# Zero test of the weights' low halves: one ScalarE pass per pair of weight jobs, read as 32-bit words, on a new slot schedule

A Trainium2 kernel in raw Bass, reviewed for correctness before it was run.

## The reference

~~~python
import numpy as np
import jax
import jax.numpy as jnp
def _softmax(x, axis=-1):
    return jax.nn.softmax(x, axis=axis)
def _gelu(x):
    return jax.nn.gelu(x, approximate=True)
def _silu(x):
    return jax.nn.silu(x)
def _sigmoid(x):
    return jax.nn.sigmoid(x)
def _layernorm(x, axis=-1, eps=1e-05):
    m = jnp.mean(x, axis=axis, keepdims=True)
    v = jnp.var(x, axis=axis, keepdims=True)
    return (x - m) / jnp.sqrt(v + eps)
def _scatter_add(tgt, idx, src, axis=0):
    return tgt.at[idx].add(src)
def _segment_sum(src, seg, n):
    return jax.ops.segment_sum(src, seg, n)
kernel_name = 'mk_sandwich_d1_jaxref_r8_27681c'
def setup_inputs(seed: int=0):
    np.random.seed(seed)
    _w = jnp.asarray
    def _L0_attn_setup():
        import jax, jax.numpy as jnp
        import numpy as np
        BLOCK = 32
        NUM_HEADS = 16
        HEAD_DIM = 128
        FP4_GRID = jnp.array([0.0, 0.5, 1.0, 1.5, 2.0, 3.0, 4.0, 6.0], dtype=jnp.float32)
        def quantize_to_mxfp4(w, block_size=BLOCK):
            D, F = w.shape
            blocks = w.reshape(D // block_size, block_size, F)
            amax = jnp.max(jnp.abs(blocks), axis=1)
            e = jnp.floor(jnp.log2(jnp.maximum(amax, 1e-12) / 6.0))
            scale = jnp.exp2(e)
            v = blocks / scale[:, None, :]
            idx = jnp.argmin(jnp.abs(jnp.abs(v)[..., None] - FP4_GRID), axis=-1)
            codes = jnp.sign(v) * FP4_GRID[idx]
            return (codes.reshape(D, F).astype(jnp.float32), scale.astype(jnp.float32))
        def _mxfp4_matmul(x, codes, scales, block_size=BLOCK):
            w = codes * jnp.repeat(scales, block_size, axis=0)
            return x @ w
        key = jax.random.key(seed)
        ks = jax.random.split(key, 9)
        B, S, D = (2, 256, 256)
        feat = NUM_HEADS * HEAD_DIM
        x = jax.random.normal(ks[0], (B, S, D), dtype=jnp.float32)
        def make_w(k, din, dout):
            w = jax.random.normal(k, (din, dout), dtype=jnp.float32) * (1.0 / np.sqrt(din))
            return quantize_to_mxfp4(w, BLOCK)
        wq_codes, wq_scales = make_w(ks[1], D, feat)
        wk_codes, wk_scales = make_w(ks[2], D, feat)
        wv_codes, wv_scales = make_w(ks[3], D, feat)
        wo_codes, wo_scales = make_w(ks[4], feat, D)
        bq = jnp.zeros((feat,), jnp.float32)
        bk = jnp.zeros((feat,), jnp.float32)
        bv = jnp.zeros((feat,), jnp.float32)
        bo = jnp.zeros((D,), jnp.float32)
        return {'x': x, 'wq_codes': wq_codes, 'wq_scales': wq_scales, 'bq': bq, 'wk_codes': wk_codes, 'wk_scales': wk_scales, 'bk': bk, 'wv_codes': wv_codes, 'wv_scales': wv_scales, 'bv': bv, 'wo_codes': wo_codes, 'wo_scales': wo_scales, 'bo': bo}
    _L0_attn_in = _L0_attn_setup()
    def _L0_ffn_setup():
        import jax, jax.numpy as jnp
        import numpy as np
        TOP_K = 6
        N_GROUP = 8
        TOPK_GROUP = 3
        CAPACITY = 96
        RSF = 1.0
        key = jax.random.key(seed)
        ks = jax.random.split(key, 8)
        B, S, H = (1, 512, 256)
        E, M = (64, 176)
        MS = 352
        sc = 0.02
        return {'hidden_states': jax.random.normal(ks[0], (B, S, H), jnp.float32), 'gate_weight': jax.random.normal(ks[1], (E, H), jnp.float32) * sc, 'Wg': jax.random.normal(ks[2], (E, M, H), jnp.float32) * sc, 'Wu': jax.random.normal(ks[3], (E, M, H), jnp.float32) * sc, 'Wd': jax.random.normal(ks[4], (E, H, M), jnp.float32) * sc, 'Sg': jax.random.normal(ks[5], (MS, H), jnp.float32) * sc, 'Su': jax.random.normal(ks[6], (MS, H), jnp.float32) * sc, 'Sd': jax.random.normal(ks[7], (H, MS), jnp.float32) * sc}
    _L0_ffn_in = _L0_ffn_setup()
    _d = {'L0_attn_x': _L0_attn_in['x'], 'L0_attn_wq_codes': _L0_attn_in['wq_codes'], 'L0_attn_wq_scales': _L0_attn_in['wq_scales'], 'L0_attn_bq': _L0_attn_in['bq'], 'L0_attn_wk_codes': _L0_attn_in['wk_codes'], 'L0_attn_wk_scales': _L0_attn_in['wk_scales'], 'L0_attn_bk': _L0_attn_in['bk'], 'L0_attn_wv_codes': _L0_attn_in['wv_codes'], 'L0_attn_wv_scales': _L0_attn_in['wv_scales'], 'L0_attn_bv': _L0_attn_in['bv'], 'L0_attn_wo_codes': _L0_attn_in['wo_codes'], 'L0_attn_wo_scales': _L0_attn_in['wo_scales'], 'L0_attn_bo': _L0_attn_in['bo'], 'L0_ffn_gate_weight': _L0_ffn_in['gate_weight'], 'L0_ffn_Wg': _L0_ffn_in['Wg'], 'L0_ffn_Wu': _L0_ffn_in['Wu'], 'L0_ffn_Wd': _L0_ffn_in['Wd'], 'L0_ffn_Sg': _L0_ffn_in['Sg'], 'L0_ffn_Su': _L0_ffn_in['Su'], 'L0_ffn_Sd': _L0_ffn_in['Sd']}
    _x0 = _d['L0_attn_x']
    _d['L0_attn_x'] = jax.random.normal(jax.random.fold_in(jax.random.key(seed), 1), (16, 256, 256), dtype=_x0.dtype)
    del _x0
    return _d
def reference(L0_attn_x, L0_attn_wq_codes, L0_attn_wq_scales, L0_attn_bq, L0_attn_wk_codes, L0_attn_wk_scales, L0_attn_bk, L0_attn_wv_codes, L0_attn_wv_scales, L0_attn_bv, L0_attn_wo_codes, L0_attn_wo_scales, L0_attn_bo, L0_ffn_gate_weight, L0_ffn_Wg, L0_ffn_Wu, L0_ffn_Wd, L0_ffn_Sg, L0_ffn_Su, L0_ffn_Sd):
    def _L0_attn_ref(x, wq_codes, wq_scales, bq, wk_codes, wk_scales, bk, wv_codes, wv_scales, bv, wo_codes, wo_scales, bo):
        import jax, jax.numpy as jnp
        import numpy as np
        BLOCK = 32
        NUM_HEADS = 16
        HEAD_DIM = 128
        FP4_GRID = jnp.array([0.0, 0.5, 1.0, 1.5, 2.0, 3.0, 4.0, 6.0], dtype=jnp.float32)
        def quantize_to_mxfp4(w, block_size=BLOCK):
            D, F = w.shape
            blocks = w.reshape(D // block_size, block_size, F)
            amax = jnp.max(jnp.abs(blocks), axis=1)
            e = jnp.floor(jnp.log2(jnp.maximum(amax, 1e-12) / 6.0))
            scale = jnp.exp2(e)
            v = blocks / scale[:, None, :]
            idx = jnp.argmin(jnp.abs(jnp.abs(v)[..., None] - FP4_GRID), axis=-1)
            codes = jnp.sign(v) * FP4_GRID[idx]
            return (codes.reshape(D, F).astype(jnp.float32), scale.astype(jnp.float32))
        def _mxfp4_matmul(x, codes, scales, block_size=BLOCK):
            w = codes * jnp.repeat(scales, block_size, axis=0)
            return x @ w
        B, S, D = x.shape
        q = _mxfp4_matmul(x, wq_codes, wq_scales) + bq
        k = _mxfp4_matmul(x, wk_codes, wk_scales) + bk
        v = _mxfp4_matmul(x, wv_codes, wv_scales) + bv
        q = q.reshape(B, S, NUM_HEADS, HEAD_DIM)
        k = k.reshape(B, S, NUM_HEADS, HEAD_DIM)
        v = v.reshape(B, S, NUM_HEADS, HEAD_DIM)
        scores = jnp.einsum('bqhd,bkhd->bhqk', q, k) / jnp.sqrt(jnp.float32(HEAD_DIM))
        attn = jax.nn.softmax(scores, axis=-1)
        out = jnp.einsum('bhqk,bkhd->bqhd', attn, v).reshape(B, S, NUM_HEADS * HEAD_DIM)
        return _mxfp4_matmul(out, wo_codes, wo_scales) + bo
    def _L0_ffn_ref(hidden_states, gate_weight, Wg, Wu, Wd, Sg, Su, Sd):
        import jax, jax.numpy as jnp
        import numpy as np
        TOP_K = 6
        N_GROUP = 8
        TOPK_GROUP = 3
        CAPACITY = 96
        RSF = 1.0
        B, S, H = hidden_states.shape
        E, M, _ = Wg.shape
        K, NG, TG, C = (TOP_K, N_GROUP, TOPK_GROUP, CAPACITY)
        x = hidden_states.reshape(-1, H)
        T = x.shape[0]
        logits = x.astype(jnp.float32) @ gate_weight.astype(jnp.float32).T
        scores = jax.nn.softmax(logits, axis=-1)
        group_scores = scores.reshape(T, NG, E // NG).max(axis=-1)
        _, gidx = jax.lax.top_k(group_scores, TG)
        gmask = jnp.zeros((T, NG), scores.dtype).at[jnp.arange(T)[:, None], gidx].set(1.0)
        smask = jnp.repeat(gmask, E // NG, axis=1)
        tmp_scores = jnp.where(smask > 0, scores, 0.0)
        topk_w, topk_i = jax.lax.top_k(tmp_scores, K)
        topk_w = topk_w * RSF
        flat = topk_i.reshape(-1)
        oh = jax.nn.one_hot(flat, E, dtype=jnp.int32)
        pos = jnp.sum(jnp.cumsum(oh, axis=0) * oh, axis=-1) - 1
        slot = flat * C + jnp.minimum(pos, C - 1)
        tok = jnp.arange(T * K) // K
        buf = jnp.zeros((E * C, H), x.dtype).at[slot].set(x[tok]).reshape(E, C, H)
        g = jnp.einsum('ech,emh->ecm', buf, Wg)
        u = jnp.einsum('ech,emh->ecm', buf, Wu)
        out = jnp.einsum('ecm,ehm->ech', jax.nn.silu(g) * u, Wd).reshape(E * C, H)
        yk = out[slot].reshape(T, K, H)
        y = jnp.sum(yk * topk_w[..., None].astype(yk.dtype), axis=1)
        shared = jax.nn.silu(x @ Sg.T) * (x @ Su.T) @ Sd.T
        return (y + shared).reshape(B, S, H)
    x = L0_attn_x
    x = x + _layernorm(_L0_attn_ref(_layernorm(x, axis=-1), L0_attn_wq_codes, L0_attn_wq_scales, L0_attn_bq, L0_attn_wk_codes, L0_attn_wk_scales, L0_attn_bk, L0_attn_wv_codes, L0_attn_wv_scales, L0_attn_bv, L0_attn_wo_codes, L0_attn_wo_scales, L0_attn_bo), axis=-1)
    x = x + _layernorm(_L0_ffn_ref(_layernorm(x, axis=-1), L0_ffn_gate_weight, L0_ffn_Wg, L0_ffn_Wu, L0_ffn_Wd, L0_ffn_Sg, L0_ffn_Su, L0_ffn_Sd), axis=-1)
    return x
_drawn_inputs = setup_inputs
def setup_inputs(seed=0):
    import zlib
    import numpy as np
    out = dict(_drawn_inputs(seed))
    spreads = {'L0_attn_bq': (0.0, 0.1),
     'L0_attn_bk': (0.0, 0.1),
     'L0_attn_bv': (0.0, 0.1),
     'L0_attn_bo': (0.0, 0.1)}
    factors = {}
    for name, (base, spread) in spreads.items():
        noise = np.random.default_rng([zlib.crc32(name.encode()), seed]).standard_normal(out[name].shape)
        drawn = base * np.exp(spread * noise) if base else spread * noise
        out[name] = jnp.asarray(drawn.astype(out[name].dtype))
    for name, factor in factors.items():
        out[name] = (out[name] * factor).astype(out[name].dtype)
    return out
~~~

## The kernel before

This version passed the check below.

Parts that the change does not touch are left out, as marked.

~~~python
from contextlib import ExitStack
import concourse.bass as bass
from concourse import mybir
F32 = mybir.dt.float32
F16 = mybir.dt.float16
U32 = mybir.dt.uint32
I32 = mybir.dt.int32
ALU = mybir.AluOpType
ACT = mybir.ActivationFunctionType
AX = mybir.AxisListType.X
NP = 8
NH = 16
NI = NP * NH
NU = 2 * NI
D = 256
E = 64
CAP = 96
NST = 8
W_AT = (0, 0, 1, 2, 2, 3, 4, 5, 5, 6, 7, 7, 8, 9, 11, 12, 13, 13, 13, 14, 15, 16, 16, 17)
W_LEAD = (1, 1, 2)
CHECK_AT = (0, 1, 1, 2, 2, 2, 3, 3, 4, 5, 5, 5, 8, 8, 8, 9, 9, 10, 12, 12, 12, 14, 15, 15, 15, 16, 16, 17, 18, 19, 19,
 19)
FLAG_AT = 19
BRANCH_AT = 24
SCALE = 128.0 ** -0.5
SX, SW, SV, SP_, SO = 4.0, 4.0, 2.0, 64.0, 128.0
SG, SA = 64.0, 64.0
GROUPS = (6, 7, 0, 1, 2, 3, 4, 5)
BATCH = ((0, 1), (2, 3), (4, 5, 6), (7, 8, 9), (10, 11, 12), (13, 14, 15))
MIXED = (9, 11, 13, 15)
PLAIN = [i for i in range(16) if i not in MIXED]
AHEAD = 2
REPEATS = 8
POOL_LAST = ("s0 s1 s2 s3 s4 s5 s6 s7 s8 s9 s10 x0 s11 x1 s12 x2 s13 x3 s14 x4 s15 x5 x6 x7 "
             "x8 x10 x12 x14").split()
DVE_LAST = "b0 b1 b2 b3 b4 v9 b5 v11 v13 v15".split()
EPS = 1e-5
RSQRT_MAGIC = float(0x5F3759DF)
FAR = 1.0e6
ROW = D + E + 1
NRING = 18
LATE = 6
INTO = {2: ("U", 18), 8: ("U", 19), 14: ("U", 20), 20: ("D", 6), 26: ("U", 21), 32: ("U", 22), 38: ("U",
        23), 44: ("D", 7)}
INTO.update({46 + 2 * g: ("W", g) for g in range(8)})
NB = 6
NBZ, BUF_ZERO_AT = CAP * E // 256, 20
NYZ, Y_ZERO_AT = 2 * (2 * NP - LATE), 68
NPT = 3
ORDER = {'pe': ([('S', 0), ('S', -1), ('Q', -2), ('V', -6), ('K', -2), ('PV', 4), ('WO', 6), ('bg', 0)],
        [('PV', 4), ('bg', 0), ('WO', 6)]),
 'act': ([('bg', 0), ('exp', 0), ('bg', 0), ('exp', -1), ('Q', -2)],
         [('bg', 0), ('P', 1), ('V', -5), ('bg', 0), ('P', 0), ('O', 5), ('bg', 0)]),
 'dve': ([('max', 0), ('O', 6), ('max', -1), ('recip', 0), ('bg', 0), ('scale', 0), ('bg', 0)],
         [('recip', 0), ('K', -1), ('bg', 0), ('bg', 0), ('P', 1), ('bg', 0), ('V', -5)]),
 'pool': ([('bg', 0)], [('norm', 0), ('bg', 0), ('lo', 0), ('bg', 0)]),
 'sp': ([('bg', 0), ('T', 1)], [('bg', 0), ('T', 1)])}
PAIRS = ("Q", "K", "V")
def lags(who, name):
    return [lag for part in ORDER[who] for n, lag in part if n == name]
FIRST = {n: max([1] + [(1 - lag) // 2 for who in ORDER for lag in lags(who, n)]) for n in PAIRS}
FIRST["V"] = max(FIRST["V"], 3)
FIRST.update({"O": 0})
WO_LAG = max(lags("pe", "WO"))
TAIL_AT = 2 * ((max(WO_LAG, max(lags("act", "O")), max(lags("dve", "O"))) - 3 + 1) // 2)
def pe_place(slot, name):
    return slot, [n for n, _ in ORDER["pe"][slot % 2]].index(name)
def slot_work(who, u, work):
    order, part = DRAIN.get((who, u), ORDER[who][u % 2]), 0
    for j, (name, lag) in enumerate(order):
        w = u - lag
        if who in PLACE["x"]:
            work["at"](u, j)
        if name in STEPS:
            work[name](lag)
        elif name in FIRST:
            assert w % 2 == 0
            if FIRST[name] <= w // 2 < NI:
                work[name](w // 2)
        elif name == "bg":
            work[name](u, part, sum(n == "bg" for n, _ in order))
            part += 1
        elif 0 <= w < NU:
            work[name](w)
TURN_X = (12, 16)
X_SHIFT = 4
TURN_P = (21, 23)
SHARED_AT = (214, 215, 216, 217)
PE_AT = (24, 32)
STORE_AT = (22, 25)
PROLOGUE = {"act": "wxwwxwxww", "dve": "xxxxxxxxxxxxxxxxxwxwxwwww"}
KEEP_AT = (30, 39)
PLACE = {'x': {'dve': ((1, 2), (2, 3), (2, 4), (3, 2), (5, 1), (5, 2), (5, 4), (6, 2), (6, 5), (6, 6), (7, 2), (8, 3),
               (8, 4), (8, 6), (8, 6), (8, 6), (9, 2), (11, 5), (12, 1)),
       'act': ((9, 3), (9, 5), (9, 6), (10, 1), (11, 1), (11, 2)),
       'pool': ()},
 'p': {'dve': ((6, 3), (6, 4), (7, 2), (7, 4), (8, 3), (8, 4), (9, 4), (9, 4), (10, 1), (10, 2), (10, 4),
# ... lines 98 to 102 left out
               (34, 5), (35, 5), (36, 3), (36, 5), (37, 2)),
       'act': ((11, 6), (12, 0), (12, 0), (12, 1), (17, 2), (17, 3), (18, 2), (19, 0), (19, 5), (20, 3),
               (26, 0)),
       'pool': ((11, 3), (12, 0), (12, 0), (13, 0), (37, 0), (37, 3), (38, 0), (39, 1), (40, 0), (42, 0),
# ... lines 107 to 114 left out
TAIL_ORDER = {'pe': 'U1 U2 U3 U4 D0 U5 U6 U7 c39 U8 c44 U9 D1 U10 c64 U11 D2 U12 U13 U14 c73 U15 D3 U16 U17 D4 D5',
 'dve': 'c6 l0 c7 a1 c10 a2 c12 l1 c15 a3 c17 l2 c20 a4 c26 l3 c29 a5 c36 l4 l5 a6 a7 c43 l6 c47 l7 '
       'a8 c59 a9 c68 l8 l9 c71 a10 l10 a11 c72 a12 l11 a13 c75 l12 l13 a14 a15 l14 l15 a16 a17 l16 '
       'l17',
 'act': 'h0 s1 s2 h1 s3 h2 c19 s4 h3 h4 y0 s5 h5 s6 c37 s7 y1 c41 h6 h7 s8 c48 s9 h8 y2 s10 y3 h9 s11 '
       'h10 s12 y4 h11 h12 s13 s14 s15 h13 y5 h14 h15 s16 y6 y7 s17 h16 h17 y8 y9 y10 y11'}
def tail_work(who, chain, work):
# ... lines 122 to 126 left out
STEPS = ("U", "D", "s", "h", "a", "l", "hi_w", "lo_w")
DRAIN = {
# ... lines 129 to 131 left out
    ("pe", 259): [("PV", 4), ("WO", 7), ("WO", 6), ("bg", 0)],
    ("act", 253): ORDER["act"][1] + [("hi_w", 0), ("hi_w", 1)],
    ("act", 255): [("bg", 0), ("P", 1), ("bg", 0), ("O", 5), ("P", 0), ("s", 0), ("hi_w", 2), ("bg", 0)],
    ("act", 257): [("bg", 0), ("bg", 0), ("O", 5), ("hi_w", 3), ("bg", 0), ("bg", 0), ("bg", 0)],
    ("dve", 254): [("max", 0), ("O", 6), ("max", -1), ("lo_w", 0), ("lo_w", 1), ("recip", 0), ("bg", 0), ("scale", 0),
                   ("bg", 0)],
# ... lines 138 to 140 left out
REST = {(6, 11): 2, (6, 18): 5, (7, 3): 11, (7, 6): 12, (7, 9): 13, (7, 12): 14, (7, 15): 15, (7, 18): 16, (7, 21): 17}
LB_AT = 14
class Chain:
    def __init__(self, sem, plan):
        self.sem, self.plan, self.n = sem, plan, 0
        self.tail, self.tails = None, 0
    def step(self, engine, slot, fn, waits=(), alone=False):
# ... lines 148 to 152 left out
        def run(eng):
# ... lines 154 to 157 left out
            fn(eng).then_inc(self.sem, 1)
        self.plan[engine].setdefault(slot, []).append(run)
        return self.n
    def place(self, engine, fn):
        self.plan[engine].setdefault(self.tail + self.tails, []).append(fn)
        self.tails += 1
def build(nc, x, wc, wsc, wo_c, wo_s, bqkv, bo, gateT, sguT, sdT, ewT, ewd, out):
    ctx = ExitStack()
    with ctx:
        def sb(name, shape, dt=F32):
            return ctx.enter_context(nc.sbuf_tensor(name, shape, dt))
        def sem(name):
            return ctx.enter_context(nc.semaphore(name))
        bank = [ctx.enter_context(nc.psum_tensor(f"bank{i}", [128, 512], F32)) for i in range(8)]
        bS, bV, bO, bACC, bP0, bP1 = bank[0:2], bank[2], bank[3], bank[4:6], bank[6], bank[7]
        Hd = nc.dram_tensor("Hd", [4096, D], F32, kind="Internal").ap()
        Xd = nc.dram_tensor("Xd", [2048, D], F32, kind="Internal").ap()
        BUF = nc.dram_tensor("BUF", [CAP * E, ROW], F32, kind="Internal").ap()
        Y = [nc.dram_tensor(f"Y{i}", [4096, D], F32, kind="Internal").ap() for i in range(2)]
        X = sb("X", [128, 4, 4, D])
        W = sb("W", [128, 4, 2, 4096], F16)
        SCf = sb("SCf", [128, 1408])
        SSf = sb("SSf", [128, 1024])
        XN = sb("XN", [128, 4, D])
        RB = sb("RB", [128, 8192])
        RBh = RB[:, :].bitcast(F16)
        XT = RBh[:, 0:4096].rearrange("p (b l c n) -> p b l c n", b=2, l=2, c=2)
        QK = RB[:, 2048:4096].rearrange("p (b m n) -> p b m n", b=2, m=2)
        V = RBh[:, 8192:16384].rearrange("p (b l t n) -> p b l t n", b=2, l=2, t=4)
        P = sb("P", [128, 2, 512])
        PH = sb("PH", [128, 2, 2, 512], F16)
        PT = sb("PT", [128, 2, 2, 2, 2, 128], F16)
        O = sb("O", [128, 2, 512], F16)
        A = sb("A", [128, 4, D])
        RT = sb("RT", [128, 2, 4, ROW])
        HT = sb("HT", [128, NP, 2, 2, 512], F16)
        SSh = SSf[:, :].bitcast(F16)
        PHB = [PH[:, 0, :, :], PH[:, 1, :, :], SSh[:, 0:1024].rearrange("p (l n) -> p l n", l=2)]
        PTB = [PT[:, 0, :, :, :, :], PT[:, 1, :, :, :, :],
               SSh[:, 1024:2048].rearrange("p (l t c q) -> p l t c q", l=2, t=2, c=2)]
        XH = SCf[:, 0:1024].bitcast(F16).rearrange("p (l c t n) -> p l c t n", l=2, c=2, t=4)
        AH = A[:, :, :].rearrange("p t n -> p (t n)").bitcast(F16).rearrange("p (l c t n) -> p l c t n", l=2, c=2, t=4)
        HTf = HT[:, :, :, :, :].rearrange("p g a b c -> p (g a b c)").bitcast(F32)
        stage = HTf.rearrange("p (k b n) -> p k b n", k=2, b=NST)
        SC_, SS_ = stage[:, 0, :, :], stage[:, 1, :, :]
        W95 = sb("W95", [128, 32, E])
        ident = sb("ident", [128, 128])
        tri = sb("tri", [128, 128], F16)
        ones = sb("ones", [128, 128], F16)
        bo1 = sb("bo1", [128, D])
        unused = sb("unused", [128, 512], F16)
        bqk = sb("bqk", [128, 3, NH])
        gTf = sb("gTf", [128, 2, E])
        gT = sb("gT", [128, 2, 2, E], F16)
        iota64 = sb("iota64", [128, E])
        iota8 = sb("iota8", [128, 8])
        K64 = sb("K64", [128, E])
        tid = sb("tid", [128, 32])
        nm0 = sb("nm0", [128, 4, 2])
        rs = sb("rs", [128, 4, 2])
        rr = sb("rr", [128, 4, 2])
        r64 = sb("r64", [128, 4, 2])
        st = sb("st", [128, 2, 4, 6])
        mv = sb("mv", [128, 2, 4, 2])
        nw = sb("nw", [128, 2, 4, 4])
        Af = A[:, :, :].rearrange("p t n -> p (t n)")
        ST = [st[:, k, :, :] for k in range(2)]
        MV = [mv[:, k, :, :] for k in range(2)]
        NW = [nw[:, k, :, :] for k in range(2)]
        fST = [Af[:, g * 24:(g + 1) * 24].rearrange("p (t n) -> p t n", t=4) for g in range(NP)]
        fMV = Af[:, 192:256].rearrange("p (t n) -> p t n", t=32)
        fNW = Af[:, 256:384].rearrange("p (k t) -> p k t", k=4)
        gm0 = sb("gm0", [128, 4])
        gm1 = sb("gm1", [128, 4])
        gsum = sb("gsum", [128, 4])
        grec = sb("grec", [128, 4])
        Sx = sb("Sx", [128, 4, E])
        Tm = sb("Tm", [128, 4, E + 2])
        gs = sb("gs", [128, 4, 8])
        g8 = sb("g8", [128, 4, 8])
        gi = sb("gi", [128, 4, 8], U32)
        geq = sb("geq", [128, 4, 3, 8])
        gk = sb("gk", [128, 4, 8])
        t8 = sb("t8", [128, 4, 8])
        Tr = sb("Tr", [128, 4, E + 2])
        M = sb("M", [128, 4, E], F16)
        MC = sb("MC", [128, E], F16)
        Ms = sb("Ms", [128, E])
        L = sb("L", [128, E])
        Ls = sb("Ls", [128, E])
        C1 = sb("C1", [128, 4, E])
        Lt = C1
        lowsum = C1[:, 0, 0:32]
        low1, low2 = Ms[:, 32:33], Ms[0:1, 33:34]
        low3 = Ms[0:1, 34:35].bitcast(U32)
        c8 = sb("c8", [128, 4, 8])
        ix = sb("ix", [128, 2, 4, 8], U32)
        zrow = sb("zrow", [128, ROW])
        Wf = W[:, :, :, :].rearrange("p a b c -> p (a b c)").bitcast(F32)
        at = [0]
        def take(n, dt=F32):
            a = Wf[:, at[0]:at[0] + n]
            at[0] += n
            return a if dt == F32 else a.bitcast(dt)
        sgf = SCf[:, 0:1408].rearrange("p (m c n) -> p m c n", m=2, c=2)
        sdf = XN[:, 0:3, :]
        sgh = take(1408, F16).rearrange("p (l m c n) -> p l m c n", l=2, m=2, c=2)
        sdh = take(768, F16).rearrange("p (l j n) -> p l j n", l=2, j=3)
        sl = take(1024).rearrange("p (b n) -> p b n", b=2)
        af = take(1024).rearrange("p (b n) -> p b n", b=2)
        ah = take(3072, F16).rearrange("p (b l j n) -> p b l j n", b=2, l=2, j=3)
        yst = take(2048).rearrange("p (b t n) -> p b t n", b=2, t=4)
        shared_end = at[0]
        BE = take(NB * ROW).rearrange("p (b n) -> p b n", b=NB)
        BT = take(2 * 192).rearrange("p (b n) -> p b n", b=2)
        sl2 = take(2 * 192).rearrange("p (b n) -> p b n", b=2)
        ac2 = take(2 * 192).rearrange("p (b j n) -> p b j n", b=2, j=2)
        OW = take(4 * 256).rearrange("p (b n) -> p b n", b=4)
        OUT95 = take(256)
        LB = take(ROW)
        assert at[0] <= 16384
        assert 8192 <= shared_end
        fin = [a.rearrange("p (k t n) -> p k t n", k=2, t=4) for a in
               [RB[:, k * 2048:(k + 1) * 2048] for k in range(4)] +
               [HTf[:, 0:2048], HTf[:, 2048:4096], Wf[:, 4224:4224 + 2048], Wf[:, 4224 + 2048:4224 + 4096]]]
        x1 = [SCf[:, 0:1024].rearrange("p (t n) -> p t n", t=4), SSf[:, 0:1024].rearrange("p (t n) -> p t n", t=4),
              XN[:, :, :], P[:, :, :].rearrange("p a (b n) -> p (a b) n", n=D)] + [X[:, g, :, :] for g in range(4)]
        def flat(a, dims):
            return a.rearrange(dims).bitcast(F32)
        HW = [HTf[:, k * 1216:(k + 1) * 1216] for k in range(5)]
        WHOLE = {**{k: RB[:, k * 1216:(k + 1) * 1216] for k in range(6)}, 6: take(1216), 7: HW[0], 8: HW[1], 9: HW[2],
                 10: SCf[:, 0:1216], 15: RT[:, 0, :, :].rearrange("p t c -> p (t c)")[:, 0:1216], 16: HW[3], 17: HW[4]}
        EG = {b: a[:, 0:704] for b, a in WHOLE.items()}
        ED = {b: a[:, 704:1216] for b, a in WHOLE.items()}
        XNf, Pf = XN[:, :, :].rearrange("p t n -> p (t n)"), P[:, :, :].rearrange("p a n -> p (a n)")
        EG[11], ED[11] = SSf[:, 0:704], XNf[:, 0:512]
        EG[12], ED[12] = Pf[:, 0:704], XNf[:, 512:1024]
        EG[13], ED[13] = flat(PH[:, :, :, :], "p b l n -> p (b l n)")[:, 0:704], flat(O[:, :, :], "p l n -> p (l n)")
        EG[14], ED[14] = flat(PT[:, :, :, :, :, :], "p b l t c q -> p (b l t c q)")[:, 0:704], Af[:, 512:1024]
        assert len(EG) == NRING and at[0] <= 16384 and 5 * 1216 <= LATE * 1024
        W95T = Wf[0:64, 0:4096]
        YL = {g: HTf[:, g * 1024:(g + 1) * 1024].rearrange("p (t n) -> p t n", t=4) for g in range(LATE, NP)}
        wix = sb("wix", [96, NB, 1], U32)
        lmax = sb("lmax", [64, 1])
        lix = sb("lix", [64, 1], U32)
        names = ("c0 cg cd gt S e r rs pn ph pld plp pv oh ol wo q ql k kl v vh vl xc po wm wh wl "
                 "lf lc tx th lt lh lp xr fo hd bi yi dd lb sw swh swl sg ssl saf sah sal sdn sy et ebt eg esl eac eo eow wix wt wtc fa fp fd fs fn fb fx fy").split()
        s = {n: sem(f"s_{n}") for n in names + ["mx"]}
        s_x = [sem(f"s_x{i}") for i in range(4)]
        s_st = [sem(f"s_st{i}") for i in range(NST)]
        s_pt = [sem(f"s_pt{i}") for i in range(NPT)]
        s_x1 = [sem(f"s_x1{i}") for i in range(2)]
        s_sc = [sem(f"s_sc{i}") for i in range(2)]
# ... lines 311 to 315 left out
        s_fl = [sem(f"s_fl{i}") for i in range(NP)]
        plan = {k: {} for k in ("pe", "act", "dve", "pool", "sp")}
        XC, PO, LC = Chain(s["xc"], plan), Chain(s["po"], plan), Chain(s["lc"], plan)
        PRO = -1
        END = NU + TAIL_AT + 3
# ... lines 321 to 323 left out
        def stats(ch, which, at, src, waits=()):
# ... lines 325 to 344 left out
            yield ch.step("dve", at("dve"), lambda e: e.tensor_scalar(v, mv[:, :, 1], EPS, None, ALU.add))
            yield ch.step("dve", at("dve"), lambda e: e.tensor_scalar(y.bitcast(I32), v.bitcast(I32), -0.5, RSQRT_MAGIC,
                                                                ALU.mult, ALU.add))
            for k in range(3):
# ... lines 349 to 354 left out
        def normal(ch, which, at, dst, src, waits=()):
# ... lines 356 to 366 left out
            if at is whole:
# ... lines 368 to 377 left out
                yield ch.step("dve", at("dve"), two, waits)
                yield ch.step("act", at("act"), others, [(ch.sem, n)] + list(waits), alone=True)
            elif at is first:
                yield ch.step("act", at("act"), four, waits)
            else:
                for t in range(4):
                    yield ch.step("act", at("act"), one(t), () if t else waits, alone=t > 0)
        def whole(who):
            return END
# ... lines 387 to 393 left out
        def halves(ch, at, src, dst, waits=()):
            for c in range(2):
                ch.step("act", at("act"),
                        lambda e, c=c: e.activation(dst(0, c), src(c), ACT.Copy, scale=SX), () if c else waits)
            for c in range(2):
# ... lines 399 to 405 left out
        def turn(ch, slot, at, src, c, dst, waits=(), wr=()):
# ... lines 407 to 410 left out
            ch.step("pe", slot, pe, waits)
            ch.step("act", at("act"),
                    lambda e: e.activation(dst(0), bP1[:, :], ACT.Copy, scale=SX), wr)
            n = ch.step("dve", at("dve"),
# ... lines 415 to 427 left out
        def x_jobs(bp):
            g = bp % 4
            base = (bp - 1) * 32
            def load(eng):
                if bp >= 4:
                    eng.wait_ge(s_x1[bp % 2], 32 * ((bp - 4) // 2 + 1))
                eng.dma_start(X[:, g, :, :], x[bp * 512:(bp + 1) * 512, :].rearrange("(t p) d -> p t d", p=128)
                              ).then_inc(s_x[g], 16)
            plan["sp"].setdefault(PRO if bp < 3 else base, []).append(load)
            begin = base + (X_SHIFT if bp == 1 else 0)
            at = places("x", begin) if bp else first
            put(stats, XC, 0, at, lambda t: X[:, g, t, :], [(s_x[g], 16 * (bp // 4 + 1))])
            put(normal, XC, 0, at, lambda t: XN[:, t, :], lambda t: X[:, g, t, :])
            if bp:
                ready = halves(XC, at, lambda c: XN[:, :, c * 128:(c + 1) * 128], lambda l, c: XH[:, l, c, :, :],
                               [(s["tx"], 32 * (bp - 1))])
                def turned(eng, l):
                    eng.wait_ge(s["xc"], ready)
                    eng.wait_ge(s["k"], 16 * (bp - 1))
                    turn_rows(eng, XT[:, bp % 2, l, :, :], XH[:, l, :, :, :], s["tx"])
                for l in range(2):
                    plan["sp"].setdefault(begin + TURN_X[l], []).append(lambda e, l=l: turned(e, l))
                xt_ready[bp] = (s["tx"], 32 * bp)
                return
            for c in range(2):
                turn(XC, PRO, at, lambda t, c: XN[:, t, c * 128:(c + 1) * 128], c,
                     lambda l, c=c: XT[:, bp % 2, l, c, :], [(s["cg"], 2)])
            xt_ready[bp] = (s["xc"], XC.n)
        wjobs = []
        for m, ch in [(0, 0), (1, 0), (2, 0), (2, 1), (3, 0), (0, 1), (1, 1), (2, 2), (3, 1),
                      (0, 2), (1, 2), (2, 3), (3, 2), (0, 3), (1, 3), (3, 3)]:
            wjobs += [(m, ch, 0), (m, ch, 1)]
        w_ready = {}
        def w_job(n):
            m, chn, c = wjobs[n]
            b = n % NST
            slot = PRO if n < 6 else n - 6 if n < NST else W_AT[n - NST]
            def load(eng):
                if n >= NST:
                    eng.wait_ge(s["wl"], n - NST + 1)
                h = chn * 4 + c * 2
                for buf, q, o in ((SC_, wc, wo_c), (SS_, wsc, wo_s)):
                    if m < 3:
                        eng.dma_start(buf[:, b, :], q[m, c * 128:(c + 1) * 128, chn * 512:(chn + 1) * 512]
                                      ).then_inc(s_st[b], 16)
                    else:
                        eng.dma_start(buf[:, b, :].rearrange("p (h n) -> p h n", h=2),
                                      o[h * 128:(h + 2) * 128, :].rearrange("(h p) n -> p h n", p=128)
                                      ).then_inc(s_st[b], 16)
            cnt = 2 * (n // NST + 1)
            plan["sp"].setdefault(slot if n < NST else max(0, slot - W_LEAD[0]), []).append(load)
            if m < 3:
                o = c * 2048 + chn * 512
            else:
                o = (chn * 4 + c * 2) * 256
            hi, lo = W[:, m, 0, o:o + 512], W[:, m, 1, o:o + 512]
            def scaled(eng):
                eng.wait_ge(s_st[b], 16 * cnt)
                eng.tensor_tensor(SC_[:, b, :], SC_[:, b, :], SS_[:, b, :], ALU.mult).then_inc(s["wm"], 1)
            def high(eng):
                eng.wait_ge(s["wm"], n + 1)
                eng.activation(hi, SC_[:, b, :], ACT.Copy, scale=SW).then_inc(s["wh"], 1)
            def low(eng):
                eng.wait_ge(s["wh"], n + 1)
                eng.scalar_tensor_tensor(out=lo, in0=SC_[:, b, :], scalar=SW, in1=hi,
                                         op0=ALU.mult, op1=ALU.subtract).then_inc(s["wl"], 1)
            def check(eng):
                eng.wait_ge(s["wl"], n + 1)
                if n:
                    eng.wait_ge(s["lf"], n)
                eng.activation(unused[:, :], lo, ACT.Abs, accum_out=lowsum[:, n:n + 1]).then_inc(s["lf"], 1)
            act_at, dve_at = (slot, slot) if n < NST else (slot + W_LEAD[1], slot + W_LEAD[2])
            plan["pool"].setdefault(PRO if n < NST else slot, []).append(scaled)
            plan["act"].setdefault(act_at, []).append(high)
            plan["dve"].setdefault(dve_at, []).append(low)
            plan["act"].setdefault(CHECK_AT[n], []).append(check)
            w_ready[wjobs[n]] = n + 1
        def flag_jobs():
            def rows(eng):
                eng.wait_ge(s["lf"], 32)
                return eng.tensor_reduce(low1, lowsum, AX, ALU.max)
            LC.step("dve", FLAG_AT, rows)
            LC.step("pe", FLAG_AT + 2, lambda e: e.transpose(bP1[0:1, 0:128], low1, ident[:, :]), [k_read(FLAG_AT + 2)])
            n = LC.step("dve", FLAG_AT + 3, lambda e: e.tensor_reduce(low2, bP1[0:1, 0:128], AX, ALU.max))
            p1_busy[FLAG_AT + 2] = (LC.sem, n)
            return LC.step("dve", FLAG_AT + 3, lambda e: e.tensor_scalar(low3, low2, 0.0, None, ALU.is_gt))
        ht_ready, acc_free, a_free = {}, {}, {}
        def post_jobs(bp):
            g, base = bp % 4, (bp + 1) * 32
            rt = bp % 2
            last = bp + 1 == NP
            at = whole if last else places("p", base)
            def pe_at(k):
                return END if last else base + PE_AT[k]
            for h in range(2):
                acc_free[(bp, h)] = PO.step(
                    "dve", END - 1 if last and h == 0 else at("dve"),
                    lambda e, h=h: e.scalar_tensor_tensor(out=A[:, 2 * h:2 * h + 2, :],
                                                          in0=bACC[h][:, :].rearrange("p (t n) -> p t n", t=2),
                                                          scalar=1.0 / (SO * SW),
                                                          in1=bo1[:, :].unsqueeze(1).broadcast_to([128, 2, D]),
                                                          op0=ALU.mult, op1=ALU.add),
                    [(s["wo"], (bp + 1) * 32 - 1 + h), (s["cd"], 16 * 2), (s["th"], 32 * bp)])
            if last:
                PO.step("dve", END, lambda e: e.memset(LB[0:E, D:D + E], 1.0), [(s["wo"], NU)])
                PO.step("dve", END, lambda e: e.memset(LB[0:E, D + E:ROW], FAR))
            put(stats, PO, 1, at, lambda t: A[:, t, :])
            put(normal, PO, 1, at, lambda t: A[:, t, :], lambda t: A[:, t, :])
            who, n = ("dve", 2) if last else ("pool", 1)
            for t in range(0, 4, n):
                PO.step(who, at(who), lambda e, t=t, n=n: e.tensor_tensor(
                    X[:, g, t:t + n, :], X[:, g, t:t + n, :], A[:, t:t + n, :], ALU.add), alone=not last and t > 0)
            a_free[bp] = PO.n
            put(stats, PO, 1, at, lambda t: X[:, g, t, :])
            w = []
            if bp >= 2:
                w = [(s_sc[rt], 16 * 24 * (bp // 2)), (s["hd"], 32 * (bp - 1))]
            n = put(normal, PO, 1, at, lambda t: RT[:, rt, t, 0:D], lambda t: X[:, g, t, :], w)
            def rows(d, h):
                o = bp * 512 + h * 256
                return d[o:o + 256, :].rearrange("(t p) d -> p t d", p=128)
            def store(eng, h, n=n):
                eng.wait_ge(s["po"], n)
                if bp and h == 0:
                    eng.wait_ge(s["hd"], 32 * bp)
                eng.dma_start(rows(Hd, h), RT[:, rt, 2 * h:2 * h + 2, 0:D]).then_inc(s["hd"], 16)
            def keep(eng, h, n=n):
                eng.wait_ge(s["po"], n)
                eng.dma_start(rows(Xd, h), X[:, g, 2 * h:2 * h + 2, :]).then_inc(s_x1[bp % 2], 16)
            for h in range(2):
                plan["sp"].setdefault(END + 100 if last else base + STORE_AT[h], []).append(
                    lambda e, h=h: store(e, h))
                if bp < 4:
                    plan["sp"].setdefault(base + KEEP_AT[h], []).append(lambda e, h=h: keep(e, h))
            if last:
                banks = (bP1, bO)
                def last_turn(eng, c, n=n):
                    eng.wait_ge(s["po"], n)
                    eng.wait_ge(s["ol"], NI)
                    for t in range(4):
# ... lines 568 to 575 left out
                for c in range(2):
                    PO.place("act", lambda e, c=c: last_high(e, c))
                for c in range(2):
                    PO.step("dve", at("dve"), lambda e, c=c: e.scalar_tensor_tensor(
# ... lines 580 to 582 left out
            else:
# ... lines 584 to 589 left out
                for l in range(2):
                    plan["sp"].setdefault(base + TURN_P[l], []).append(lambda e, l=l: turned(e, l))
                ht_ready[bp] = (s["th"], 32 * (bp + 1))
            def logits(eng):
# ... lines 594 to 607 left out
            def gexp(eng):
                for t in range(4):
                    r = eng.activation(Sx[:, t, :], Sx[:, t, :], ACT.Exp, bias=gm1[:, t:t + 1],
                                       scale=1.0 / (SX * SG), accum_out=gsum[:, t:t + 1])
                return r
            PO.step("act", at("act"), gexp)
            PO.step("dve", at("dve"), lambda e: e.tensor_reduce(
                gs[:, :, :], Sx[:, :, :].rearrange("p t (g k) -> p t g k", k=8), AX, ALU.max))
# ... lines 616 to 660 left out
            else:
                plan["pe"].setdefault(pe_at(1), []).append(place_rows)
            PO.step("dve", at("dve"), lambda e: e.scalar_tensor_tensor(
                out=C1[:, :, :], in0=pp, scalar=-float(E), in1=K64[:, :].unsqueeze(1).broadcast_to([128, 4, E]),
                op0=ALU.mult, op1=ALU.add), [(s["lp"], bp + 1)])
            PO.step("dve", at("dve"), lambda e: e.tensor_tensor(C1[:, :, :], C1[:, :, :], M[:, :, :], ALU.mult))
            PO.step("dve", at("dve"), four(lambda e, t: e.max(c8[:, t, :], C1[:, t, :])))
            w = [(s_sc[rt], 16 * 24 * (bp // 2))] if bp >= 2 else []
            ranked = PO.step("dve", at("dve"), lambda e: e.tensor_scalar(
# ... lines 670 to 675 left out
            for t in range(4):
                for k in range(6):
# ... lines 678 to 685 left out
                    if last:
                        plan["pool"].setdefault(END + 100, []).append(scatter)
                    else:
                        place = at("pool")
                        plan["pool"].setdefault(place if place[0] < END else place[0], []).append(scatter)
            if not last:
                PO.step("dve", at("dve"), lambda e: e.tensor_reduce(
# ... lines 693 to 703 left out
        for who, kinds in PROLOGUE.items():
            parts = {"x": iter(plan[who][PRO][:-6]), "w": iter(plan[who][PRO][-6:])}
            plan[who][PRO] = [next(parts[kind]) for kind in kinds]
            assert not [f for part in parts.values() for f in part]
        LOW_READY = flag_jobs()
# ... lines 709 to 712 left out
        A_FREE = a_free[NP - 1]
        LAST = END + 101
        PO.step("pe", LAST, lambda e: e.transpose(bP1[0:E, 0:128], L[:, :], ident[:, :]))
        PO.step("dve", LAST, lambda e: e.tensor_reduce(lmax[:, :], bP1[0:E, 0:128], AX, ALU.max))
        PO_END = PO.step("dve", LAST, lambda e: e.tensor_scalar(lix[:, :], lmax[:, :], -1.0, 0.0, ALU.add, ALU.max))
        def last_tokens(eng):
            eng.wait_ge(s["po"], PO_END)
            eng.wait_ge(s["hd"], 32 * NP)
            eng.indirect_dma_start(LB[0:E, 0:D], None, Hd, bass.IndirectOffsetOnAxis(ap=lix[:, 0:1], axis=0),
                                   bounds_check=4095, oob_is_err=False).then_inc(s["lb"], 16)
        plan["pool"][END + 100].insert(LB_AT, last_tokens)
        def last_rows(eng):
            eng.wait_ge(s["lb"], 16)
            eng.wait_ge(s["po"], PO_END)
            eng.wait_ge(s["bi"], 16 * NBZ)
            eng.dma_start(BUF[(CAP - 1) * E:CAP * E, :], LB[0:E, :]).then_inc(s["dd"], 16)
        plan["sp"].setdefault(END + 101, []).append(last_rows)
        LB_ = (bACC[0], bACC[1], bV, bO, bS[0], bS[1], bP1)
        NL = len(LB_)
        root = bP0[:, 0:64].rearrange("p (k t) -> p k t", k=2)
        MV_ = bP0[:, 128:192].rearrange("p (t n) -> p t n", n=2)
# ... lines 734 to 739 left out
        def run_plan(who, eng, slot, k=0, n=1):
            fs = plan[who].get(slot, [])
            for f in fs[len(fs) * k // n:len(fs) * (k + 1) // n]:
                f(eng)
        SLOTS = range(0, END)
        def at_place(who, eng):
            return lambda u, j: [f(eng) for f in plan[who].get((u, j), [])]
        def chain_run(who, eng):
            done = [0]
# ... lines 749 to 753 left out
        GB = ((bV, bP0), (bS[0], bS[1]), (bV, bO))
        MT = (128, 128, 96)
        SHARED = [(sgh[:, 0, m, :, :], sgh[:, 1, m, :, :], sgf[:, m, :, :]) for m in range(2)] + [
# ... lines 757 to 868 left out
        def _(eng):
# ... lines 870 to 901 left out
            for u in SLOTS:
                slot_work("pool", u, {"norm": norm, "lo": p_low_plain, "bg": lambda *a: run_plan("pool", eng, *a),
                                      "at": at_place("pool", eng)})
            for slot in range(END, END + 102):
# ... lines 906 to 935 left out
        def _(eng):
            PASS = ((0, 0), (0, 1), (1, 0))
# ... lines 938 to 1022 left out
            def shared_up(k):
                g, j = divmod(k, 3)
                M_ = MT[j]
# ... lines 1026 to 1153 left out
            LATER = [i for i in range(2 * NP) if place(i)[0] >= LATE]
# ... lines 1155 to 1167 left out
        def _(eng):
# ... lines 1169 to 1177 left out
            def v_high(j):
# ... lines 1179 to 1181 left out
                eng.activation(V[:, j // 4 % 2, 0, j % 4, :], bV[:, :], ACT.Copy, scale=SV / (SX * SW)
                               ).then_inc(s["vh"], 1)
            run_plan("act", eng, PRO)
            for i in range(FIRST["Q"]):
                q_out(i)
# ... lines 1187 to 1195 left out
            def exp(u):
# ... lines 1197 to 1199 left out
                for t in range(2):
                    r = eng.activation(P[:, u % 2, t * 256:(t + 1) * 256], bS[u % 2][:, t * 256:(t + 1) * 256],
                                       ACT.Exp, bias=nm0[:, u % 4, t:t + 1],
                                       accum_out=rs[:, u % 4, t:t + 1])
                r.then_inc(s["e"], 1)
            def p_high(w):
# ... lines 1206 to 1217 left out
            work = {"O": o_high, "Q": q_out, "V": v_high,
                    "exp": exp, "P": p_high, "at": at_place("act", eng),
                    "bg": lambda *a: run_plan("act", eng, *a)}
            def shared_high(n):
                hi, f = SHARED[n][0], SHARED[n][2]
# ... lines 1223 to 1240 left out
            for u in SLOTS:
                slot_work("act", u, work)
            def act_down(n):
                g, h = divmod(n, 2)
# ... lines 1245 to 1250 left out
                if h and g < LATE:
                    eng.wait_ge(s["sy"], 2 * (g + 1))
                    eng.dma_start(Y[0][g * 512:(g + 1) * 512, :].rearrange("(t p) d -> p t d", p=128),
                                  yst[:, g % 2, :, :]).then_inc(s_ys[g % 2], 16)
            tail_work("act", chain_run("act", eng), {"s": act_silu, "h": act_high, "y": act_down})
            def w95_out(g):
                eng.wait_ge(s["wt"], g + 1)
# ... lines 1258 to 1303 left out
        def _(eng):
# ... lines 1305 to 1357 left out
            def shared_low(n):
                hi, lo, f = SHARED[n]
                eng.wait_ge(s["swh"], n + 1)
                eng.scalar_tensor_tensor(out=lo, in0=f, scalar=SG, in1=hi, op0=ALU.mult, op1=ALU.subtract
                                         ).then_inc(s["swl"], 1)
            def dve_af(k):
# ... lines 1364 to 1407 left out
            def last_stats(n):
# ... lines 1409 to 1419 left out
                step(eng.tensor_scalar(v, MV_[:, c0:c1, 1], EPS, None, ALU.add))
                step(eng.tensor_scalar(y.bitcast(I32), v.bitcast(I32), -0.5, RSQRT_MAGIC, ALU.mult, ALU.add))
                for k in range(3):
                    step(eng.tensor_tensor(b, v, y, ALU.mult))
# ... lines 1424 to 1438 left out
def kernel(**inputs):
# ... lines 1440 to 1463 left out
    args = [nc.dram_tensor(k, a.shape, _mybir.dt.from_np(a.dtype), kind="ExternalInput").ap()
            for k, a in arrays.items()]
    out = nc.dram_tensor("out_0", (4096, 256), _mybir.dt.float32, kind="ExternalOutput").ap()
# ... lines 1467 to 1470 left out
~~~

## The change

The kernel splits the scaled weights into fp16 high and low parts, and it tests whether every low part is zero so that a later branch can skip work. This change runs one test per pair of weight jobs instead of one per job, and reads two fp16 values as one int32 word. ScalarE then issues 16 passes over 256×2 words instead of 32 passes over 512 halves. The partial sums shrink to 16 columns, and the passes are spread one per slot over slots 4 to 19.

~~~diff
--- before.py
+++ after.py
@@ -17,10 +17,9 @@
 CAP = 96
 NST = 8
 W_AT = (0, 0, 1, 2, 2, 3, 4, 5, 5, 6, 7, 7, 8, 9, 11, 12, 13, 13, 13, 14, 15, 16, 16, 17)
 W_LEAD = (1, 1, 2)
-CHECK_AT = (0, 1, 1, 2, 2, 2, 3, 3, 4, 5, 5, 5, 8, 8, 8, 9, 9, 10, 12, 12, 12, 14, 15, 15, 15, 16, 16, 17, 18, 19, 19,
- 19)
+CHECK_AT = tuple(range(4, 20))
 FLAG_AT = 19
 BRANCH_AT = 24
 SCALE = 128.0 ** -0.5
 SX, SW, SV, SP_, SO = 4.0, 4.0, 2.0, 64.0, 128.0
@@ -246,9 +245,9 @@
         L = sb("L", [128, E])
         Ls = sb("Ls", [128, E])
         C1 = sb("C1", [128, 4, E])
         Lt = C1
-        lowsum = C1[:, 0, 0:32]
+        lowsum = C1[:, 0, 0:16]
         low1, low2 = Ms[:, 32:33], Ms[0:1, 33:34]
         low3 = Ms[0:1, 34:35].bitcast(U32)
         c8 = sb("c8", [128, 4, 8])
         ix = sb("ix", [128, 2, 4, 8], U32)
@@ -491,21 +490,29 @@
                 eng.wait_ge(s["wh"], n + 1)
                 eng.scalar_tensor_tensor(out=lo, in0=SC_[:, b, :], scalar=SW, in1=hi,
                                          op0=ALU.mult, op1=ALU.subtract).then_inc(s["wl"], 1)
             def check(eng):
+                k = n // 2
                 eng.wait_ge(s["wl"], n + 1)
-                if n:
-                    eng.wait_ge(s["lf"], n)
-                eng.activation(unused[:, :], lo, ACT.Abs, accum_out=lowsum[:, n:n + 1]).then_inc(s["lf"], 1)
+                if k:
+                    eng.wait_ge(s["lf"], k)
+                both = W[:, m, 1, :].bitcast(I32)
+                if m < 3:
+                    both = both.rearrange("p (c n) -> p c n", c=2)[:, :, chn * 256:(chn + 1) * 256]
+                else:
+                    both = both[:, chn * 512:(chn + 1) * 512].rearrange("p (c n) -> p c n", c=2)
+                eng.activation(unused[:, :].rearrange("p (c n) -> p c n", c=2), both, ACT.Abs,
+                               accum_out=lowsum[:, k:k + 1]).then_inc(s["lf"], 1)
             act_at, dve_at = (slot, slot) if n < NST else (slot + W_LEAD[1], slot + W_LEAD[2])
             plan["pool"].setdefault(PRO if n < NST else slot, []).append(scaled)
             plan["act"].setdefault(act_at, []).append(high)
             plan["dve"].setdefault(dve_at, []).append(low)
-            plan["act"].setdefault(CHECK_AT[n], []).append(check)
+            if c == 1:
+                plan["act"].setdefault(CHECK_AT[n // 2], []).append(check)
             w_ready[wjobs[n]] = n + 1
         def flag_jobs():
             def rows(eng):
-                eng.wait_ge(s["lf"], 32)
+                eng.wait_ge(s["lf"], 16)
                 return eng.tensor_reduce(low1, lowsum, AX, ALU.max)
             LC.step("dve", FLAG_AT, rows)
             LC.step("pe", FLAG_AT + 2, lambda e: e.transpose(bP1[0:1, 0:128], low1, ident[:, :]), [k_read(FLAG_AT + 2)])
             n = LC.step("dve", FLAG_AT + 3, lambda e: e.tensor_reduce(low2, bP1[0:1, 0:128], AX, ALU.max))
~~~

## The check

The check is the build for the chip, then a run in the instruction-level simulator with its race detector on. The run must end, and the outputs must be finite and agree with the reference within bounds. The ways it can end:

A. it passes
B. a data race: two accesses to the same memory (SBUF, PSUM or DRAM) that nothing orders, a PSUM bank conflict among them
C. a semaphore race: a wait that different increments can meet, or an increment or clear that is not ordered with a wait and can change what the wait sees
D. deadlock or hang: instructions wait on each other for ever, whether the build finds the cycle, the simulator stops, or the run times out
E. NaN or inf turns up in an output or on the way
F. wrong values: finite, but they differ from the reference by more than the check allows
G. a read of memory that was never written or still holds another tile's data, or an access out of bounds
H. the build refuses the kernel: no space, an operand or instruction that the hardware rules do not allow, or a check of the builder such as low-precision accumulation
I. the chip stops the program with an error

## The review, before the run

**Views.** For `m < 3` a job starts at fp16 offset `c*2048 + chn*512`, which is word `c*1024 + chn*256`. The new view, `(c n)` with c=2 sliced `chn*256:(chn+1)*256`, covers exactly those words. For `m == 3` the offset `(chn*4 + c*2)*256` is word `chn*512 + c*256`, which also matches. Input and output are both [128, 2, 256], and every start is word-aligned. Safe.

**Counts.** `if c == 1` selects odd n, so there are 16 checks with k = 0..15. Each waits `lf >= k` and adds 1, and `rows` waits for 16. `lowsum` has 16 columns, all written before the reduction. The `lf` chain also orders the rewrites of `unused`. Safe.

**Data order.** `eng.wait_ge(s["wl"], n + 1)` with odd n covers both jobs of the pair, because VectorE issues the `low` jobs in ascending n. No race on `W`.

**Numerics.** Codes times power-of-two scales fit fp16, so the low parts should be zero. A −0 low half would read as a nonzero word: 0x8000 in the upper half gives 2^31 after Abs, which overflows the fp16 `unused`. This needs `hi` to become +0 where the product is −0. Subtracting equal signed zeros gives +0, so the case depends on how Copy treats −0. This is a real but secondary doubt. The int32 operand itself should convert to fp32 on read.

**Schedule.** For n ≥ 8, `high` is on ScalarE at `W_AT[n-8]+1` and `low` is on VectorE at `W_AT[n-8]+2`. Slots of `low` against the new check slots:

- n=9: 2 against 8; n=15: 7 against 11; n=21: 11 against 14.
- n=23: 14 against 15; n=25: 15 against 16; n=27: 16 against 17.
- n=29: `W_AT[21]` = 16, so `low` is in slot 18, and `CHECK_AT[14]` = 18.
- n=31: 19 against 19.

The last two share a slot, so the order inside the slot decides.

Slot 19 is odd. `recip(19)` needs `exp(19)`, which ScalarE ran in slot 18 through `('exp', -1)`. The single check falls in the last of three `bg` parts. `low(31)` is in VectorE's second part, and `rows` is in the third. The old code had the same arrangement for n=31. Safe.

Slot 18 is even and deserves the least trust. ScalarE's list there is [check for n=29, `high(31)`], in the order the jobs append them. Its order is `('bg', 0), ('exp', 0), ('bg', 0), ('exp', -1), ...`. With two entries and two parts, `fs[0:1]` puts the check **before** `exp(18)`. The check waits `wl >= 30`, which is the completion of `low(29)`.

VectorE's slot 18 list is [`low(29)`, `low(30)`]. Its order is `max, O, max, recip, bg, scale, bg`, so `low(29)` comes after `recip(18)`. The body of `recip` is not shown. It must use the row sums that `exp(18)` writes through `accum_out=rs[:, u % 4, ...]`, because `scale(18)` follows in the same slot. `exp(18)` occurs nowhere else in the ScalarE stream.

The cycle is:

1. The ScalarE check waits for `low(29)`.
2. `low(29)` sits behind `recip(18)` on VectorE.
3. `recip(18)` waits for `exp(18)`.
4. `exp(18)` sits behind the check on ScalarE.

The Trainium skill's PSUM page says the ScalarE and VectorE queues are strict FIFO, so neither engine can step past its wait. The old table avoided this: check 28 was at slot 18 with `low(28)` at 17, and check 29 was at slot 19. No check in an even slot shared that slot with its `low`.

Chances: A 11%, B 3%, C 1%, D 72%, E 6%, F 2%, G 1%, H 3%, I 1%.

Forecast: D

## The result

The version deadlocked.

~~~text
DeadlockException: Deadlock detected!
simulate(): machine quiescent with 22 timeline(s) still parked — deadlock:
  core 0 I-1863: parked on SemWait { wait: SyncWait { sync_type: semaphore, id: 106, ant_name: Some("s_r"), wait_mode: sem_ge_imm, wait_value: Some(20), wait_reg: None }, receive_overhead_ns: 35 }
  core 0 I-1864: parked on DeviceAcquire { device: Engine { engine: Pool, component: WAIT_STAGE }, role: OTHER, parts: DeviceParts { mask: 65535, mode: 0 } }
  core 0 I-1866: parked on DeviceAcquire { device: Engine { engine: Pool, component: WAIT_STAGE }, role: OTHER, parts: DeviceParts { mask: 65535, mode: 0 } }
  core 0 I-1868: parked on DeviceAcquire { device: Engine { engine: Pool, component: WAIT_STAGE }, role: OTHER, parts: DeviceParts { mask: 65535, mode: 0 } }
  core 0 I-1869: parked on DeviceAcquire { device: Engine { engine: Pool, component: WAIT_STAGE }, role: OTHER, parts: DeviceParts { mask: 65535, mode: 0 } }
  core 0 I-1871: parked on DeviceAcquire { device: Engine { engine: Pool, component: WAIT_STAGE }, role: OTHER, parts: DeviceParts { mask: 65535, mode: 0 } }
  core 0 I-1873: parked on DeviceAcquire { device: Engine { engine: Pool, component: WAIT_STAGE }, role: OTHER, parts: DeviceParts { mask: 65535, mode: 0 } }
  core 0 I-1874: parked on DeviceAcquire { device: Engine { engine: Pool, component: WAIT_STAGE }, role: OTHER, parts: DeviceParts { mask: 65535, mode: 0 } }
  core 0 I-1876: parked on DeviceAcquire { device: Engine { engine: Pool, component: WAIT_STAGE }, role: OTHER, parts: DeviceParts { mask: 65535, mode: 0 } }
  core 0 I-1883: parked on DeviceAcquire { device: Engine { engine: Pool, component: ISSUE_QUEUE }, role: OTHER, parts: DeviceParts { mask: 65535, mode: 0 } }
  core 0 I-201: parked on SemWait { wait: SyncWait { sync_type: semaphore, id: 110, ant_name: Some("s_pld"), wait_mode: sem_ge_imm, wait_value: Some(10), wait_reg: None }, receive_overhead_ns: 0 }
  core 0 I-21137: parked on SemWait { wait: SyncWait { sync_type: semaphore, id: 127, ant_name: Some("s_wl"), wait_mode: sem_ge_imm, wait_value: Some(30), wait_reg: None }, receive_overhead_ns: 4 }
  core 0 I-25256: parked on SemWait { wait: SyncWait { sync_type: semaphore, id: 105, ant_name: Some("s_e"), wait_mode: sem_ge_imm, wait_value: Some(19), wait_reg: None }, receive_overhead_ns: 7 }
  core 0 I-25258: parked on DeviceAcquire { device: Engine { engine: DVE, component: WAIT_STAGE }, role: OTHER, parts: DeviceParts { mask: 65535, mode: 0 } }
  core 0 I-25260: parked on DeviceAcquire {
~~~

## The repair

A later version passed the same check. Against the failing version:

~~~diff
--- before.py
+++ after.py
@@ -12,19 +12,19 @@
 NH = 16
 NI = NP * NH
 NU = 2 * NI
 D = 256
 E = 64
 CAP = 96
 NST = 8
 W_AT = (0, 0, 1, 2, 2, 3, 4, 5, 5, 6, 7, 7, 8, 9, 11, 12, 13, 13, 13, 14, 15, 16, 16, 17)
 W_LEAD = (1, 1, 2)
-CHECK_AT = tuple(range(4, 20))
+CHECK_AT = (4, 5, 6, 7, 8, 9, 10, 11, 12, 13, 14, 15, 16, 17, 19, 19)
 FLAG_AT = 19
 BRANCH_AT = 24
 SCALE = 128.0 ** -0.5
 SX, SW, SV, SP_, SO = 4.0, 4.0, 2.0, 64.0, 128.0
 SG, SA = 64.0, 64.0
 GROUPS = (6, 7, 0, 1, 2, 3, 4, 5)
 BATCH = ((0, 1), (2, 3), (4, 5, 6), (7, 8, 9), (10, 11, 12), (13, 14, 15))
 MIXED = (9, 11, 13, 15)
 PLAIN = [i for i in range(16) if i not in MIXED]
~~~

## Why

**Where the instructions sit.** Take job n=29. `W_AT[21]` is 16, so `act_at, dve_at = ... (slot + W_LEAD[1], slot + W_LEAD[2])` puts `high(29)` on ScalarE in slot 17 and `low(29)` on VectorE in slot 18. The new `CHECK_AT = tuple(range(4, 20))` puts its check, k=14, on ScalarE in slot 18 as well.

ScalarE, slot 18, follows `[('bg', 0), ('exp', 0), ('bg', 0), ('exp', -1), ('Q', -2)]`. By the code shown, its list for that slot holds two entries: the check for n=29, then `high(31)`. `fs[len(fs) * k // n:len(fs) * (k + 1) // n]` gives the first `bg` the entry `fs[0:1]`. The order is therefore: check(29), `exp(18)`, `high(31)`, `exp(19)`.

VectorE, slot 18, follows `max, O, max, recip, bg, scale, bg`, and its list is `low(29)`, `low(30)`. The order is therefore: `recip(18)`, `low(29)`, `scale(18)`, `low(30)`.

**Who waits for whom.**
- The check runs `eng.wait_ge(s["wl"], n + 1)`, which is `s_wl` ≥ 30. `low` adds one per job in ascending n, so the thirtieth increment is that of `low(29)`.
- `low(29)` stands behind `recip(18)`. Each `exp` ends in `r.then_inc(s["e"], 1)`, so the row sums of `exp(18)` are marked by the nineteenth increment, `s_e` ≥ 19.
- `exp(18)` stands behind the check.

This is a cycle of two waits and two program orders. The tool shows both waits: I-21137 parked on `s_wl` with `wait_value: Some(30)`, and I-25256 parked on `s_e` with `wait_value: Some(19)`. DVE entries are queued behind the latter. The Pool wait for `s_r` at 20 fits `norm(19)` waiting for a later `recip`, so it is a consequence of the cycle and not part of it.

**The repair.** Only `CHECK_AT` changes: entry 14 moves from 18 to 19, so slot 19 holds the checks for n=29 and n=31. On ScalarE both `exp(18)` and `exp(19)` come earlier, in slot 18. With two entries and three `bg` parts, check(29) falls in the second part and check(31) in the third. `low(29)` can now finish after `recip(18)`. `low(31)` on VectorE in slot 19 stands behind `recip(19)`, and the `exp(19)` whose row sums that must use is ahead of both checks, in slot 18.

The repair is a cure: an edge of the cycle is gone, and every wait keeps its value. The version before the change had the same property, with check 28 in slot 18 after `low(28)` in slot 17, and check 29 in slot 19.

The int32 view, the `c == 1` test, the 16 columns of `lowsum` and the wait for 16 all remain in the passing version. By themselves they do not cause the deadlock.

**Not settled.** The body of `recip` is left out, and the listing does not name the instructions. That I-25256 is `recip(18)` is inferred from the value 19 and the DVE entries behind it. That I-21137 is the check is inferred from the value 30 and the slot order. A TensorE consumer that uses `w_ready` could wait for the same value, so the number alone does not exclude it. The text shown is cut off, so the rest of the 22 timelines cannot be read. The wait behind `s_pld` at 10 is not traced.

## On a chip

The same program should hang on a chip: the cycle consists of semaphore waits and of the order inside two engine streams, and the Trainium skill's PSUM page says that the ScalarE and VectorE queues are strict FIFO. The skill's page on debugging hangs lists unsatisfiable semaphore waits as a cause of kernel hangs. It was not run on a chip.

## The review in hindsight

The forecast was right, and so was the cause. The deciding step was to compare the slots of the shifted checks with the slots of their `low`, which left two ties, n=29 and n=31. The printed list leaves out n=11, 13, 17 and 19, which hold no tie. It then expanded the order inside the tied slot: "With two entries and two parts, `fs[0:1]` puts the check **before** `exp(18)`."

The odd and even slot orders differ, and the review worked out both. It cleared n=31 in slot 19 and condemned n=29 in slot 18. The repair agrees: it moves only the n=29 check and leaves n=31 where it was.

One link was inferred because the body of `recip` is left out: that `recip(18)` needs `exp(18)`. The review marked it as such, and the parked wait on `s_e` at 19 supports it. The doubt about negative zeros in the int32 view was rated secondary. The passing version keeps that view, so it did not make this check fail on its inputs. There is no real flaw to name.

## What to carry to other kernels

When a hand-made slot table is thinned or made regular, compare each entry's new slot with the slot of the instruction it waits for on the other engine. Where the two share a slot, expand the order inside it, including how the background list is cut into parts, because one entry more or fewer can move a wait ahead of the instruction that the other engine needs. A table that is safe in odd slots may not be safe in even ones. Correct semaphore counts say nothing about such a cycle.
